# A change to a kernel

A Trainium2 kernel in Tile. Each change is traced through the code before it is run; then its result is given, and at the end why.

## The inputs

From the reference program:

~~~python
kernel_name = 'mk_decoder_preln_d1_seqx_r4_c10cc1'
~~~

The reference program's inputs, by name, type and shape:

~~~text
x: float32 [2, 512, 1024]
pos_BxS: int32 [2, 512]
ctx_1024: float32 [2, 1024, 256]
L0_attn_q_weight: float32 [1024, 1024]
L0_attn_q_scale: float32 [1024]
L0_attn_k_weight: float32 [256, 1024]
L0_attn_k_scale: float32 [256]
L0_attn_v_weight: float32 [256, 1024]
L0_attn_v_scale: float32 [256]
L0_attn_o_weight: float32 [1024, 1024]
L0_attn_o_scale: float32 [1024]
L0_xattn_attn_read_w: float32 [256, 3, 4]
L0_xattn_attn_read_g: float32 [768]
L0_xattn_attn_read_b: float32 [768]
L0_xattn_qkv_w: float32 [3, 256, 256]
L0_xattn_attn_wod_w: float32 [264, 256]
L0_xattn_attn_wab_w: float32 [112, 256]
L0_xattn_attn_wab_b: float32 [112]
L0_xattn_attn_du_w: float32 [256, 8]
L0_xattn_attn_du_b: float32 [256]
L0_xattn_mlp_read_w: float32 [256, 2, 4]
L0_xattn_mlp_read_g: float32 [512]
L0_xattn_mlp_read_b: float32 [512]
L0_xattn_mlp_wod_w: float32 [264, 1024]
L0_xattn_mlp_wab_w: float32 [112, 1024]
L0_xattn_mlp_wab_b: float32 [112]
L0_xattn_mlp_du_w: float32 [256, 8]
L0_xattn_mlp_du_b: float32 [256]
L0_ffn_gate: float32 [8, 16]
L0_ffn_kernel: float32 [1024, 1024]
L0_ffn_bias: float32 [1024]
L0_ffn_lora_A: float32 [16, 32, 1024]
L0_ffn_lora_B: float32 [16, 1024, 32]
L0_ffn_lora_A_shared: float32 [32, 1024]
L0_ffn_lora_B_shared: float32 [1024, 32]
~~~

## The kernel

This version passes the check below. Parts that the changes do not touch are left out, as marked.

~~~python
import math
from contextlib import ExitStack
import numpy as np
import concourse.bass as bass
import concourse.tile as tile
from concourse import mybir
from concourse.masks import make_identity
from concourse._compat import with_exitstack
F32 = mybir.dt.float32
BF16 = mybir.dt.bfloat16
I32 = mybir.dt.int32
AF = mybir.ActivationFunctionType
ALU = mybir.AluOpType
AX = mybir.AxisListType
P = 128
NB = 2
S = 512
NT = S // P
D = 1024
ND = D // P
H = 256
NOUT = H + 112 + 8
EPS = 1e-5
TWO_PI = 2.0 * math.pi
def _head_bits(v, bits):
    m, e = math.frexp(v)
# ... lines 27 to 51 stand in the diff
        e = ctx.enter_context
        self.cp = e(tc.tile_pool(name="const", bufs=1))
        self.sb = e(tc.tile_pool(name="sb", bufs=1))
        self.ps = e(tc.tile_pool(name="ps", bufs=1, space=bass.MemoryType.PSUM))
        dram = e(tc.tile_pool(name="dram", bufs=1, space=bass.MemoryType.DRAM))
        self.kept = [[dram.tile([P, D], F32, name=f"kept{b}{q}") for q in range(NT)] for b in range(NB)]
        self.turn = 0
        self.n = 0
    def _name(self, what):
# ... lines 61 to 71 stand in the diff
        return self.sb.tile(shape, F32, tag=tag, name=self._name(tag), bufs=bufs)
    def const(self, shape, what, dtype=F32, tag=None):
        return self.cp.tile(shape, dtype, tag=tag or what, name=what)
    def bank(self, shape, dtype=F32):
# ... lines 76 to 97 stand in the diff
        self.tc.keep_in_program_order(self.nc.sync.dma_start(out=dst, in_=src))
    def exp_and_log(self):
        self.tc.keep_in_program_order(
            self.nc.scalar.preload_act_table_set("natural_log_exp_and_others")
        )
    def constants(self):
        nc = self.nc
        self.ident = self.const([P, P], "ident")
        make_identity(nc, self.ident)
        self.ident16 = self.const([P, P], "ident16", BF16)
        nc.vector.tensor_copy(self.ident16, self.ident)
        self.ones = self.const([P, P], "ones")
        nc.gpsimd.memset(self.ones, 1.0)
        self.ones16 = self.const([P, P], "ones16", BF16)
# ... lines 112 to 121 left out
        self.parts = [self.const([P, NT, 4, 32], f"parts{i}", BF16) for i in range(2)]
# ... lines 123 to 128 left out
        nc.vector.tensor_reduce(
            self.eye, self.ident.rearrange("p (j r) -> p r j", j=4), AX.X, ALU.add
        )
    def nan_to_num(self, dst, y):
        nc = self.nc
        m = self.row(list(y.shape), I32)
        nc.gpsimd.tensor_scalar(m, y, 0.0, 0.0, ALU.mult, ALU.is_equal)
        nc.gpsimd.tensor_scalar(dst, y, 1e6, -1e6, ALU.min, ALU.max)
        nc.vector.scalar_tensor_tensor(dst, y, 0.0, dst, ALU.max, ALU.min)
        nc.vector.copy_predicated(dst, m, y)
    def statistics(self, parts, n=1):
        nc = self.nc
        mv = self.small([P, n, 2], f"mv{n}")
        for o in range(n):
# ... lines 143 to 163 stand in the diff
            self.evacuate(dst[:, 4 * g : 4 * g + 4, :], self.transposes(src, g))
    def addends(self, d, src):
        nc = self.nc
        rest = self.row(list(src.shape))
        nc.scalar.copy(d[0], src)
        nc.vector.tensor_tensor(rest, src, d[0], ALU.subtract)
        nc.scalar.copy(d[1], rest)
        nc.gpsimd.tensor_tensor(d[2], rest, d[1], ALU.subtract)
# ... lines 172 to 178 stand in the diff
    def maxima(self, q, k, causal, done, before):
        nc = self.nc
        mx = self.small([P, NT, 4], "mx")
        for qt in range(NT):
            nk = (qt + 1) * P if causal else S
            s = self.scores(
                lambda j: q(j, qt * P, (qt + 1) * P), lambda j: k(j, 0, nk), slice(0, nk), not causal
            )
# ... lines 187 to 193 stand in the diff
            yield nk / 512 * 1.1 + 0.1
            t = next(before, None)
            if t is not None:
                yield t
        parts = self.parts[self.flip]
        self.flip = 1 - self.flip
        rest = self.small([P, NT, 4], "rest")
        nc.vector.tensor_scalar(parts[:, :, :, 0], mx, -1.0, None, ALU.mult)
        nc.vector.scalar_tensor_tensor(rest, mx, -1.0, parts[:, :, :, 0], ALU.mult, ALU.subtract)
        nc.vector.tensor_copy(parts[:, :, :, 1], rest)
        nc.vector.tensor_tensor(parts[:, :, :, 2], rest, parts[:, :, :, 1], ALU.subtract)
# ... lines 205 to 211 stand in the diff
            yield 0.4
        return turned()
    def attend(self, dst, q, k, v, shift, scale, causal, before):
        nc = self.nc
        out = self.bank([P, S])
        def probabilities(kt):
            q0 = kt * P if causal else 0
            s = self.scores(
                lambda j: k(j, kt * P, (kt + 1) * P), lambda j: q(j, q0, S), slice(q0, S), False
# ... lines 221 to 233 stand in the diff
            for pr in range(2):
                nc.scalar.activation(p[:, 2 * pr : 2 * pr + 2, q0:], s[pr][:, :, q0:], AF.Exp, scale=scale)
            return p
        width = [1 - kt / NT if causal else 1 for kt in range(NT)]
        p = probabilities(0)
        yield 1.6
        for kt in range(NT):
            if kt + 1 < NT:
                later = probabilities(kt + 1)
# ... lines 243 to 258 stand in the diff
        nc.scalar.copy(av, out)
        return self.finish(dst, av, None if causal else held)
    def finish(self, dst, av, added):
        nc = self.nc
        yield 0.0
        if added is None:
            sums, at = av, 16
# ... lines 266 to 272 stand in the diff
            nc.scalar.copy(sums, t)
# ... lines 274 to 280 stand in the diff
        )
        wide = self.row([P, NT, 4, 32])
        nc.vector.tensor_copy(wide, inv.unsqueeze(3).to_broadcast([P, NT, 4, 32]))
# ... lines 284 to 290 stand in the diff
        yield 0.5
    def binary_weights(self, w, dst, chunk, first):
        nc = self.nc
# ... lines 294 to 332 stand in the diff
        kv = self.slab([P, 2, 2, S])
        v = kv[:, 1].rearrange("p a (c d) -> p (a c) d", d=H)
        self.qkv[b] = (qs, kv, v)
        def features(dst, cols, col):
            t = self.bank([P, S])
            yield from self.accumulating(
                t, [(cols(i), xt[n][:, i, :]) for i in range(ND) for n in range(3)], 0.217
            )
            y = self.row([P, S])
            nc.scalar.activation(y, t, AF.Copy, scale=self.cs[:, col : col + 1])
            self.nan_to_num(dst, y)
        wq, wkv = w
        for c in range(2):
            yield from features(kv[:, 0, c, :], lambda i: wkv[:, i, c * P : (c + 1) * P], 8 + c)
        for q0 in range(0, NT, 2):
            t = self.bank([P, 2, H])
            for q in (q0, q0 + 1):
                yield from self.accumulating(
                    t[:, q - q0, :],
                    [(xt[n][:, i, q * P : (q + 1) * P], wkv[:, i, H:]) for i in range(ND) for n in range(3)],
                    0.11,
                )
            y = self.row([P, 2 * H])
            nc.vector.tensor_tensor(
                y.rearrange("p (a b) -> p a b", a=2), t,
                self.cv.unsqueeze(1).to_broadcast([P, 2, H]), ALU.mult,
            )
            self.nan_to_num(v[:, q0 : q0 + 2, :].rearrange("p a b -> p (a b)"), y)
        for c in range(8):
            yield from features(
                qs[c // 4][:, c % 4, :], lambda i: wq[c // 4][:, i, (c % 4) * P : (c % 4 + 1) * P], c
            )
# ... lines 365 to 375 left out
    def maxima_1(self, b):
        self.shifts[b] = []
        later = self.group(b, 0)
        left = iter(())
        for g in range(8):
            q, k, _ = later
            if g < 7:
                later = self.group(b, g + 1)
            left = yield from self.maxima(q, k, False, self.shifts[b], left)
        yield from left
    def attention_1(self, b):
        nc = self.nc
        at = [self.slab([P, ND, S], BF16) for _ in range(3)]
        self.at[b] = at
        later = self.group(b, 0)
        left = iter(())
        for g in range(8):
            def normalised(av, inv, g=g):
                nc.vector.tensor_tensor(av, av, inv, ALU.mult)
                self.addends([d[:, g, :] for d in at], av)
            q, k, v = later
            if g < 7:
                later = self.group(b, g + 1)
            left = yield from self.attend(
                normalised, q, k, v, self.shifts[b][g], 1.0 / math.sqrt(32.0), False, left
            )
# ... lines 402 to 420 stand in the diff
                yield from self.accumulating(
                    t,
                    [(at[n][:, i, q * P : (q + 1) * P], self.wo[h][:, i, :]) for i in range(ND) for n in range(3)],
                    0.217,
                )
                y = self.row([P, 512])
# ... lines 427 to 435 stand in the diff
        nc, a = self.nc, self.a
        T = NB * NT
        pos = self.const([P, T], "pos", I32)
        self.load(pos, a["pos"])
        work = self.page([P, D])
        used = 0
        def taken(*shape):
            nonlocal used
            n = math.prod(shape)
            used += n
            t = work[:, used - n : used]
            return t if len(shape) == 1 else t.rearrange("p (a b) -> p a b", b=shape[1])
# ... lines 448 to 458 left out
        N = T * 8
# ... lines 460 to 465 left out
        parts = taken(3, N)
        n = taken(3, N)
        high, low = n[:, 0, :], n[:, 1, :]
# ... lines 469 to 501 left out
    def rotation_table(self, b):
        nc = self.nc
        toks = slice(b * NT, (b + 1) * NT)
        sin, cos, neg = (self.sincos[:, i, :].rearrange("p (t f) -> p t f", f=8)[:, toks, :] for i in range(3))
        table = self.slab([P, 3, S])
        for kind, rows in enumerate(((cos, cos, neg, sin), (cos, cos, cos, cos), (neg, sin, neg, sin))):
            pat = self.row([P, NT, 4, 4, 8])
            for i, what in enumerate(rows):
                nc.gpsimd.tensor_copy(pat[:, :, :, i, :], what.unsqueeze(2).to_broadcast([P, NT, 4, 8]))
            pat = pat.rearrange("p t s i f -> p (t s i f)")
            self.evacuate(table[:, kind, :].rearrange("p (t n) -> p t n", n=P), self.transposes(pat, 0))
            yield 0.5
        self.table[b] = table
# ... lines 515 to 542 stand in the diff
                o = dst(c)[:, q * P : (q + 1) * P]
                if self.turn % 2:
                    nc.vector.tensor_scalar(
                        o, t[:, i, :], gb[:, 0, c : c + 1], gb[:, 1, c : c + 1], ALU.mult, ALU.add
                    )
                else:
                    nc.scalar.activation(
                        o, t[:, i, :], AF.Identity, scale=gb[:, 0, c : c + 1], bias=gb[:, 1, c : c + 1]
                    )
            yield 0.12 * m
    def state_weights(self):
        a = self.a
        self.wr1 = self.const([P, 8, 96], "read1", tag="read")
        self.load(self.wr1, a["read1"])
        self.gb1 = self.const([P, 2, 6], "gain1")
        self.load(self.gb1, a["gain1"])
    def state_inputs(self, b):
# ... lines 560 to 573 stand in the diff
        v = self.slab([P, NT, 512])
        for kind, (y, dst) in enumerate(((ys[0], qq), (ys[1], kk), (ys[1], None))):
            w = self.page([P, 2, 512])
            self.load(w, self.a["proj"][:, kind])
            for g in range(4):
                t = self.bank([P, S])
                self.accumulate(t, [(w[:, i, g * P : (g + 1) * P], y[:, i, :]) for i in range(2)])
                to = self.row([P, S]) if dst is None else dst[:, g, :]
                nc.vector.tensor_tensor(to, t, table[:, kind, :], ALU.mult)
                if dst is None:
                    nc.gpsimd.tensor_tensor(kk[:, g, :], kk[:, g, :], to, ALU.add)
                yield 1.7
        w = self.page([P, 2, 512])
# ... lines 587 to 601 left out
    def maxima_2(self, b):
        self.shifts[b] = []
        left = iter(())
        for g in range(4):
            q, k, _ = self.state[b][g]
            left = yield from self.maxima(q, k, True, self.shifts[b], left)
        yield from left
    def attention_2(self, b):
        at = self.slab([P, 4, S])
        self.at[b] = at
        left = iter(())
        for g in range(4):
            q, k, v = self.state[b][g]
            left = yield from self.attend(
                lambda av, inv, g=g: self.nc.vector.tensor_tensor(at[:, g, :], av, inv, ALU.mult),
                q, k, v, self.shifts[b][g], 0.25, True, left,
            )
        yield from left
    def write_weights(self, n, nk):
        a = self.a
        w = [self.slab([P, 4, NOUT]) for _ in range(nk // 4)]
        for i, t in enumerate(w):
            self.load(t, a[f"write{n}"][:, 4 * i : 4 * i + 4])
        if n not in self.small_weights:
            bias = self.const([P, 112], f"bias{n}")
            self.load(bias, a[f"bias{n}"].partition_broadcast(P))
            du = self.const([9, H], f"du{n}")
            self.load(du, a[f"du{n}"])
            self.small_weights[n] = bias, du
        return w, *self.small_weights[n]
    def write_all(self, b, y, nk, weights):
        nc = self.nc
        w, bias, du = weights
        t = self.bank([8, S])
        yield from self.accumulating(t, [(w[i // 4][:, i % 4, H + 112 :], y(i)) for i in range(nk)], 0.856, 2)
        low = self.row([9, S])
        nc.gpsimd.memset(low, 1.0)
        nc.vector.tensor_copy(low[0:8, :], t)
        for q in range(NT):
            toks = slice(q * P, (q + 1) * P)
            t = self.bank([P, 512])
            yield from self.accumulating(
# ... lines 644 to 650 stand in the diff
            nc.scalar.copy(z[:, :H], td)
            nc.vector.tensor_tensor(z[:, H:], t[:, H : H + 48], bias[:, :48], ALU.add)
            nc.vector.tensor_tensor(o[:, H:], t[:, H + 48 : H + 112], bias[:, 48:], ALU.add)
            yield 0.5
            e = self.row([P, H + 48])
            u = self.row([P, H + 48])
            nc.vector.scalar_tensor_tensor(e, z, -1.0, z, ALU.mult, ALU.min)
            nc.scalar.activation(e, e, AF.Exp)
            nc.vector.tensor_scalar(u, e, 1.0, None, ALU.add)
            nc.vector.scalar_tensor_tensor(e, u, -1.0, e, ALU.add, ALU.subtract)
            nc.scalar.activation(u, u, AF.Ln)
            nc.gpsimd.tensor_tensor(u, u, e, ALU.subtract)
            nc.vector.scalar_tensor_tensor(z, z, 0.0, u, ALU.max, ALU.add)
            g = self.small([P, 48], "g")
            nc.vector.tensor_scalar(g, z[:, H:], EPS, None, ALU.add)
            nc.vector.reciprocal(g, g)
            nc.vector.tensor_tensor(g, g, o[:, H : H + 48], ALU.mult)
            self.write(self.tokens(b, q), z[:, :H], z[:, H:], o[:, :H], g, o[:, H + 48 :])
    def write(self, hs, delta, spa, out, g, bskip):
# ... lines 670 to 683 left out
        nc.vector.scalar_tensor_tensor(
# ... lines 685 to 689 left out
            ALU.mult,
        )
        nc.gpsimd.tensor_tensor(n3, n3, out.unsqueeze(2).to_broadcast([P, H, 3]), ALU.mult)
        nc.vector.tensor_tensor(m3, m3, hs[:, :, 0:3], ALU.mult)
        nc.vector.tensor_tensor(hs[:, :, 0:3], m3, n3, ALU.subtract)
        k = self.row([P, H])
        nc.gpsimd.tensor_tensor(
            k.rearrange("p (s r) -> p s r", s=16),
            delta.rearrange("p (s r) -> p s r", s=16),
            bskip.unsqueeze(1).to_broadcast([P, 16, 16]),
            ALU.mult,
        )
        nc.gpsimd.tensor_tensor(k, k, out, ALU.mult)
# ... lines 703 to 713 stand in the diff
        self.load(self.wr2, a["read2"])
        self.gb2 = self.const([P, 2, 4], "gain2")
        self.load(self.gb2, a["gain2"])
# ... lines 717 to 739 stand in the diff
        nc = self.nc
        mt = self.mt[b]
        if b == 0:
            self.w2 = self.write_weights(2, ND)
        yield from self.write_all(b, lambda i: mt[i // 4][:, i % 4, :], ND, self.w2)
        for q in range(NT):
            xs = self.tokens(b, q)
            kept = self.page([P, D])
            self.load(kept, self.kept[b][q][:, :])
            nc.gpsimd.tensor_tensor(xs, xs, kept, ALU.add)
    def factors(self):
        nc, a = self.nc, self.a
        gate = self.const([P, 4, 8], "gate")
# ... lines 753 to 779 left out
        self.be = self.slab([P, 2, D])
        for b in range(2):
            for h in range(2):
# ... lines 783 to 790 left out
                self.evacuate(self.be[:, b, h * 512 : (h + 1) * 512], t)
                yield 3.4
    def dense_weights(self):
        nc, a = self.nc, self.a
        sa = self.page([P, D])
        self.load(sa, a["shared_A"])
        sbt = self.page([P, D])
        self.load(sbt, a["shared_B"])
        self.wk = []
        for h in range(2):
            for g in range(2):
# ... lines 802 to 813 stand in the diff
        self.load(self.bias, a["bias"].partition_broadcast(P))
# ... lines 815 to 832 stand in the diff
                )
        axe = self.row([P, P])
        nc.vector.tensor_copy(axe, t)
        yield 3.6
        for q in range(NT):
            toks = slice(q * P, (q + 1) * P)
            slot = slice(32 * q, 32 * q + 32)
            t = self.pair()
            for h in range(2):
                cols = slice(h * 512, (h + 1) * 512)
                yield from self.accumulating(
                    t[:, h, :],
                    [(xt[i // 4][:, i % 4, toks], self.wk[2 * h + i // 4][:, i % 4, :]) for i in range(ND)]
                    + [(axe[slot, :], self.be[slot, b, cols])],
                    0.86, 3,
                )
            y = self.page([P, D])
            nc.vector.tensor_tensor(
                y.rearrange("p (h n) -> p h n", h=2), t, self.tokens(b, q).rearrange("p (h n) -> p h n", h=2), ALU.add
            )
            self.load(self.out[b * S + q * P : b * S + (q + 1) * P, :], y)
    def build(self):
        a = self.a
# ... lines 856 to 903 stand in the diff
    Kernel(ctx, tc, a, out).build()
def _columns(v):
    return v.reshape(-1, P).T
def _rows(w):
    return w.reshape(-1, P, w.shape[1]).transpose(1, 0, 2)
def _read_blocks(w):
    o = w.shape[1]
    blocks = np.zeros((8, 32, 4, o, 32), w.dtype)
# ... lines 912 to 914 left out
def _slots(w, order):
    halves = w.reshape(16, 2, 8, H)
    slots = np.zeros((16, 4, 8, H), w.dtype)
# ... lines 918 to 928 left out
def _layout(inputs):
    g = {k: np.asarray(v) for k, v in inputs.items()}
    at, xa, ff = "L0_attn_", "L0_xattn_", "L0_ffn_"
# ... lines 932 to 967 left out
def kernel(**inputs):
# ... lines 969 to 971 left out
    arrays, args = {}, {}
    for name, v in _layout(inputs).items():
        arrays[f"in_{name}_dram"] = v
        args[name] = nc.dram_tensor(
# ... lines 976 to 982 left out
~~~

## The check

Each version is built for the chip and then run in the instruction-level simulator with its race detector on. The run must end, and the outputs must be finite and agree with the reference within bounds. A version can fail by a data race, a semaphore race, a deadlock, NaN or inf, wrong values, a read of memory that it has not written, or a refusal by the build. The simulator fills memory that was never written with NaN and refuses most reads of bytes that still belong to an earlier tile. Tile gives a tile its slot at its first write; tiles of one tag take their slots in the order in which the code first writes them, while other ready work may be reordered; a deadlock over slots is found when the kernel is built.

## Change 1, to the kernel above

~~~diff
--- before.py
+++ after.py
@@ -27,25 +27,46 @@
     return math.ldexp(math.trunc(m * 2.0**bits), e - bits)
 def _centred(v):
     return v - TWO_PI * round(v / TWO_PI)
-def weave(main, side, share):
+def beside(main, side, share):
     due = 0.0
     for t in main:
+        yield t
         due += t * share
         while side is not None and due > 0:
             t = next(side, None)
             if t is None:
                 side = None
             else:
+                yield t
                 due -= t
     if side is not None:
-        run(side)
-def run(*streams):
-    for stream in streams:
-        for _ in stream:
-            pass
+        yield from side
+def until(stream, spent):
+    while spent > 0:
+        t = next(stream)
+        spent -= t
+        yield t
+def weave(main, side, share):
+    run(beside(main, side, share))
+def run(stream):
+    for _ in stream:
+        pass
 def chain(*streams):
     for stream in streams:
         yield from stream
+def staggered(streams, behind=1):
+    waiting, going = list(streams), []
+    turn = 0
+    while waiting or going:
+        if waiting and turn % behind == 0:
+            going.append(waiting.pop(0))
+        turn += 1
+        for stream in list(going):
+            t = next(stream, None)
+            if t is None:
+                going.remove(stream)
+            else:
+                yield t
 class Kernel:
     def __init__(self, ctx, tc, a, out):
         self.tc, self.nc, self.a, self.out = tc, tc.nc, a, out
@@ -61,11 +82,11 @@
         self.n += 1
         return f"{what}_{self.n}"
     def slab(self, shape, dtype=F32):
-        return self.sb.tile(shape, dtype, tag="slab", name=self._name("slab"), bufs=13)
-    def probs(self, shape):
-        return self.sb.tile(shape, F32, tag="probs", name=self._name("probs"), bufs=4)
+        return self.sb.tile(shape, dtype, tag="slab", name=self._name("slab"), bufs=12)
+    def probs(self, shape, dtype=F32):
+        return self.sb.tile(shape, dtype, tag="probs", name=self._name("probs"), bufs=4)
     def page(self, shape):
-        return self.sb.tile(shape, F32, tag="page", name=self._name("page"), bufs=6)
+        return self.sb.tile(shape, F32, tag="page", name=self._name("page"), bufs=8)
     def row(self, shape, dtype=F32):
         return self.sb.tile(shape, dtype, tag="row", name=self._name("row"), bufs=10)
     def small(self, shape, tag, bufs=4):
@@ -76,22 +97,24 @@
         return self.ps.tile(shape, dtype, tag="bank", name=self._name("bank"), bufs=2)
     def pair(self):
         return self.ps.tile([P, 2, 512], F32, tag="pair", name=self._name("pair"), bufs=3)
-    def evacuate(self, dst, src):
+    def mm(self, *args, **kw):
+        self.tc.keep_in_program_order(self.nc.tensor.matmul(*args, **kw))
+    def turn_block(self, dst, src, ident):
+        self.tc.keep_in_program_order(self.nc.tensor.transpose(dst, src, ident))
+    def evacuate(self, dst, src, by=None):
         self.turn += 1
-        if self.turn % 2:
+        if by == "vector" or by is None and self.turn % 2:
             self.nc.vector.tensor_copy(dst, src)
         else:
             self.nc.scalar.copy(dst, src)
-    def accumulate(self, dst, pairs, pinned=False):
+    def accumulate(self, dst, pairs):
         last = len(pairs) - 1
         for i, (l, r) in enumerate(pairs):
-            m = self.nc.tensor.matmul(dst, lhsT=l, rhs=r, start=i == 0, stop=i == last)
-            if pinned and i == 0:
-                self.tc.keep_in_program_order(m)
+            self.mm(dst, lhsT=l, rhs=r, start=i == 0, stop=i == last)
     def accumulating(self, dst, pairs, each, step=8):
         last = len(pairs) - 1
         for i, (l, r) in enumerate(pairs):
-            self.nc.tensor.matmul(dst, lhsT=l, rhs=r, start=i == 0, stop=i == last)
+            self.mm(dst, lhsT=l, rhs=r, start=i == 0, stop=i == last)
             if (i + 1) % step == 0 or i == last:
                 yield each * (i % step + 1)
     def load(self, dst, src):
@@ -143,21 +166,20 @@
             st = self.small([P, 2, 6], "st")
             for i, piece in enumerate(parts[o]):
                 nc.vector.bn_stats(st[:, i, :], piece)
-            nc.vector.bn_aggr(mv[:, o, :], st)
+            nc.vector.bn_aggr(mv[:, o, :], st[:, : len(parts[o])])
         r = self.small([P, n], f"rstd{n}")
         nc.scalar.activation(r, mv[:, :, 1], AF.Ln, bias=self.eps)
         nc.scalar.activation(r, r, AF.Exp, scale=-0.5)
         return mv, r
     def normalised(self, x):
         mv, r = self.statistics([[x[:, :512], x[:, 512:]]])
-        xn = self.page([P, D])
-        self.nc.vector.tensor_scalar(xn, x, mv[:, 0, 0:1], r, ALU.subtract, ALU.mult)
-        return xn, mv, r
+        self.nc.vector.tensor_scalar(x, x, mv[:, 0, 0:1], r, ALU.subtract, ALU.mult)
+        return mv, r
     def transposes(self, src, g):
         t = self.bank([P, 4, P])
         for i in range(4):
             c = 4 * g + i
-            self.nc.tensor.transpose(t[:, i, :], src[:, c * P : (c + 1) * P], self.ident)
+            self.turn_block(t[:, i, :], src[:, c * P : (c + 1) * P], self.ident)
         return t
     def transposed(self, dst, src):
         for g in range(2):
@@ -172,7 +194,7 @@
     def scores(self, lhs, rhs, width, stop):
         s = [self.pair() for _ in range(2)]
         for j in (2, 0, 1, 3):
-            self.nc.tensor.matmul(
+            self.mm(
                 s[j // 2][:, j % 2, width], lhsT=lhs(j), rhs=rhs(j), start=True, stop=stop
             )
         return s
@@ -187,7 +209,7 @@
             for pr in range(2):
                 if causal:
                     for jj in range(2):
-                        nc.tensor.matmul(
+                        self.mm(
                             s[pr][:, jj, qt * P : nk], lhsT=self.ident16, rhs=self.late[0], start=False, stop=True
                         )
                 nc.vector.tensor_reduce(mx[:, qt, 2 * pr : 2 * pr + 2], s[pr][:, :, :nk], AX.X, ALU.max)
@@ -205,7 +227,7 @@
         def turned():
             t = self.bank([P, NT, P], BF16)
             for qt in range(NT):
-                nc.tensor.transpose(t[:, qt, :], parts[:, qt].rearrange("p j i -> p (j i)"), self.ident16)
+                self.turn_block(t[:, qt, :], parts[:, qt].rearrange("p j i -> p (j i)"), self.ident16)
             shift = self.sb.tile([P, S], BF16, tag="shift", name=self._name("shift"), bufs=8)
             nc.scalar.copy(shift, t.rearrange("p a b -> p (a b)"))
             done.append(shift)
@@ -221,13 +243,13 @@
             )
             for j in range(4):
                 if causal:
-                    nc.tensor.matmul(
+                    self.mm(
                         s[j // 2][:, j % 2, q0 : q0 + P], lhsT=self.ident16, rhs=self.late[1],
                         start=False, stop=False,
                     )
             for j in range(4):
                 r = slice(32 * j, 32 * j + 3)
-                nc.tensor.matmul(
+                self.mm(
                     s[j // 2][:, j % 2, q0:], lhsT=self.ones16[r, :], rhs=shift[r, q0:], start=False, stop=True
                 )
             p = self.probs([P, 4, S])
@@ -243,16 +265,16 @@
                 yield 1.6 * width[kt + 1]
             q0 = kt * P if causal else 0
             for j in range(4):
-                nc.tensor.matmul(
+                self.mm(
                     out[32 * j : 32 * j + 32, q0:], lhsT=v(kt, j), rhs=p[:, j, q0:],
                     start=kt == 0, stop=kt == NT - 1,
                 )
+            yield 1.1 * width[kt]
+            t = next(before, None)
             if not causal and kt:
                 nc.vector.tensor_tensor(p, held, p, ALU.add)
             held = p
-            yield 1.1 * width[kt]
             p = later
-            t = next(before, None)
             if t is not None:
                 yield t
         av = self.row([P, S])
@@ -266,7 +288,7 @@
         else:
             t = self.bank([P, S])
             for j in range(4):
-                nc.tensor.matmul(
+                self.mm(
                     t[32 * j : 32 * j + 32, :], lhsT=self.ones[:, :32], rhs=added[:, j, :], start=True, stop=True
                 )
             sums, at = self.row([P, S]), 0
@@ -274,7 +296,7 @@
             yield 1.1
         t = self.bank([P, S])
         for qt in range(NT):
-            nc.tensor.transpose(t[:, qt * P : (qt + 1) * P], sums[:, qt * P : (qt + 1) * P], self.ident)
+            self.turn_block(t[:, qt * P : (qt + 1) * P], sums[:, qt * P : (qt + 1) * P], self.ident)
         inv = self.small([P, NT, 4], "inv")
         nc.vector.reciprocal(
             inv, t.rearrange("p (a j i) -> p a j i", a=NT, i=32)[:, :, :, at]
@@ -284,7 +306,7 @@
         yield 0.5
         t = self.bank([P, S])
         for qt in range(NT):
-            nc.tensor.transpose(
+            self.turn_block(
                 t[:, qt * P : (qt + 1) * P], wide[:, qt].rearrange("p j i -> p (j i)"), self.ident
             )
         dst(av, t)
@@ -294,39 +316,45 @@
         col = slice(first + chunk, first + chunk + 1)
         wn = self.page([P, D])
         self.load(wn, w[chunk * P : (chunk + 1) * P, :])
-        nc.vector.tensor_reduce(self.mean[:, col], wn, AX.X, ALU.add, apply_absolute_value=True)
+        if first == 12:
+            ab = self.row([P, D], BF16)
+            nc.scalar.activation(ab, wn, AF.Abs, accum_out=self.mean[:, col])
+        else:
+            nc.vector.tensor_reduce(self.mean[:, col], wn, AX.X, ALU.add, apply_absolute_value=True)
         nc.vector.tensor_scalar(self.mean[:, col], self.mean[:, col], 1.0 / D, 1e-8, ALU.mult, ALU.max)
         inv = self.small([P, 1], "inv_mean")
         nc.vector.reciprocal(inv, self.mean[:, col])
         sg = self.row([P, D], BF16)
         nc.scalar.activation(sg, wn, AF.Sign, scale=inv)
         nc.vector.tensor_tensor(self.cs[:, col], self.mean[:, col], self.wscale[:, col], ALU.mult)
+        yield 0.3
         t = self.bank([P, ND, P], BF16)
         for i in range(ND):
-            nc.tensor.transpose(t[:, i, :], sg[:, i * P : (i + 1) * P], self.ident16)
-        self.evacuate(dst, t)
+            self.turn_block(t[:, i, :], sg[:, i * P : (i + 1) * P], self.ident16)
+        self.evacuate(dst, t, by="scalar" if first == 12 else None)
+        yield 0.6
     def scale_rows(self, dst, first, n):
-        nc = self.nc
         for g in range(0, n, 4):
             m = min(4, n - g)
             t = self.bank([P, 4, P])
             for i in range(m):
                 dg = self.row([P, P])
                 c = first + g + i
-                nc.vector.tensor_scalar(dg, self.ident, self.cs[:, c : c + 1], None, ALU.mult)
-                nc.tensor.matmul(t[:, i, :], lhsT=self.ones, rhs=dg, start=True, stop=True)
+                self.nc.vector.tensor_scalar(dg, self.ident, self.cs[:, c : c + 1], None, ALU.mult)
+                self.mm(t[:, i, :], lhsT=self.ones, rhs=dg, start=True, stop=True)
             self.evacuate(dst[:, g * P : (g + m) * P], t[:, :m, :].rearrange("p a b -> p (a b)"))
-    def split_inputs(self, b):
-        xt = [self.slab([P, ND, S], BF16) for _ in range(3)]
-        for q in range(NT):
+            yield 0.3 * m
+    def split_inputs(self, b, xt):
+        def tile_of(q):
             x = self.page([P, D])
             self.load(x, self.a["x"][b * S + q * P : b * S + (q + 1) * P, :])
-            xn, _, _ = self.normalised(x)
+            self.normalised(x)
+            yield 0.5
             for g in range(2):
-                t = self.transposes(xn, g)
+                t = self.transposes(x, g)
                 self.addends([d[:, 4 * g : 4 * g + 4, q * P : (q + 1) * P] for d in xt], t)
-            yield 1.1
-        return xt
+                yield 0.5
+        return staggered([tile_of(q) for q in range(NT)])
     def projections(self, b, xt, w):
         nc = self.nc
         qs = [self.slab([P, 4, S]) for _ in range(2)]
@@ -402,19 +430,20 @@
         yield from left
     def output_weights(self):
         self.wo = [self.slab([P, ND, 512], BF16) for _ in range(2)]
-        for c in range(8):
-            self.binary_weights(self.a["o_weight"], self.wo[c // 4][:, :, (c % 4) * P : (c % 4 + 1) * P], c, 12)
-            yield 0.8
+        yield from staggered(
+            [
+                self.binary_weights(self.a["o_weight"], self.wo[c // 4][:, :, (c % 4) * P : (c % 4 + 1) * P], c, 12)
+                for c in range(8)
+            ]
+        )
         self.co = self.const([P, D], "co")
-        self.scale_rows(self.co, 12, 8)
-        yield 2.0
+        yield from self.scale_rows(self.co, 12, 8)
     def output_1(self, b):
         nc = self.nc
         at = self.at[b]
-        self.x[b] = [self.slab([P, 2, D]) for _ in range(2)]
         for q in range(NT):
-            self.load(self.tokens(b, q), self.a["x"][b * S + q * P : b * S + (q + 1) * P, :])
-        for q in range(NT):
+            x = self.page([P, D])
+            self.load(x, self.a["x"][b * S + q * P : b * S + (q + 1) * P, :])
             for h in range(2):
                 cols = slice(h * 512, (h + 1) * 512)
                 t = self.bank([P, 512])
@@ -427,9 +456,8 @@
                 nc.vector.tensor_tensor(y, t, self.co[:, cols], ALU.mult)
                 clean = self.row([P, 512])
                 self.nan_to_num(clean, y)
-                xs = self.tokens(b, q)[:, cols]
-                nc.gpsimd.tensor_tensor(xs, xs, clean, ALU.add)
-            self.load(self.kept[b][q][:, :], self.tokens(b, q))
+                nc.gpsimd.tensor_tensor(x[:, cols], x[:, cols], clean, ALU.add)
+            self.load(self.kept[b][q][:, :], x)
     def tokens(self, b, q):
         return self.x[b][q // 2][:, q % 2, :]
     def rotations(self):
@@ -515,28 +543,35 @@
     def read(self, x, w, gb, nout, dst, q):
         nc = self.nc
         xt = self.page([P, ND, P])
-        self.transposed(xt, x)
-        yield 1.0
+        for g in range(2):
+            self.evacuate(xt[:, 4 * g : 4 * g + 4, :], self.transposes(x, g))
+            yield 0.5
         n = nout * 32
-        t = self.pair()
-        for c in range(8):
-            at = c % 4 * n
-            nc.tensor.matmul(t[:, c // 4, at : at + n], lhsT=xt[:, c, :], rhs=w[:, c, :], start=True, stop=True)
-        ts = [t[:, h, : 4 * n].rearrange("p (c o h) -> p c o h", c=4, o=nout) for h in range(2)]
-        mv, rstd = self.statistics([[t[:, :, o, :] for t in ts] for o in range(nout)], nout)
-        yield 2.2
         yn = self.page([P, nout, 2, 4, 32])
+        for h in range(2):
+            t = self.bank([P, 4, nout, 32])
+            for c in range(4):
+                self.mm(
+                    t[:, c].rearrange("p o h -> p (o h)"), lhsT=xt[:, 4 * h + c, :], rhs=w[:, 4 * h + c, :],
+                    start=True, stop=True,
+                )
+            for o in range(nout):
+                self.evacuate(yn[:, o, h], t[:, :, o, :])
+            yield n / 128 * 1.0
+        rows = [yn[:, o].rearrange("p a c h -> p (a c h)") for o in range(nout)]
+        mv, rstd = self.statistics([[r] for r in rows], nout)
         for o in range(nout):
-            for h in range(2):
-                nc.vector.tensor_scalar(
-                    yn[:, o, h], ts[h][:, :, o, :], mv[:, o, 0:1], rstd[:, o : o + 1], ALU.subtract, ALU.mult
-                )
+            nc.vector.tensor_scalar(
+                rows[o], rows[o], mv[:, o, 0:1], rstd[:, o : o + 1], ALU.subtract, ALU.mult
+            )
+        yield 0.5
+        yield 0.5
         yn = yn.rearrange("p o a c h -> p (o a c h)")
         for g in range(0, 2 * nout, 4):
             m = min(4, 2 * nout - g)
             t = self.bank([P, 4, P])
             for i in range(m):
-                nc.tensor.transpose(t[:, i, :], yn[:, (g + i) * P : (g + i + 1) * P], self.ident)
+                self.turn_block(t[:, i, :], yn[:, (g + i) * P : (g + i + 1) * P], self.ident)
             for i in range(m):
                 c = g + i
                 self.turn += 1
@@ -560,14 +595,18 @@
         nc = self.nc
         yield from self.rotation_table(b)
         ys = [self.page([P, 2, S]) for _ in range(3)]
-        self.norm[b] = []
-        for q in range(NT):
-            xn, mv, r = self.normalised(self.tokens(b, q))
+        self.norm[b] = {}
+        def tile_of(q):
+            x = self.page([P, D])
+            self.load(x, self.kept[b][q][:, :])
+            mv, r = self.normalised(x)
             keep = self.small([P, 2], "norm", bufs=8)
             nc.vector.tensor_copy(keep[:, 1:2], r)
             nc.vector.tensor_scalar(keep[:, 0:1], mv[:, 0, 0:1], r, -1.0, ALU.mult, ALU.mult)
-            self.norm[b].append(keep)
-            yield from self.read(xn, self.wr1, self.gb1, 3, lambda c: ys[c // 2][:, c % 2, :], q)
+            self.norm[b][q] = keep
+            yield 0.5
+            yield from self.read(x, self.wr1, self.gb1, 3, lambda c: ys[c // 2][:, c % 2, :], q)
+        yield from staggered([tile_of(q) for q in range(NT)], 4)
         table = self.table[b]
         qq = self.slab([P, 4, S])
         kk = self.slab([P, 4, S])
@@ -644,7 +683,7 @@
                 t[:, : H + 112], [(y(i)[:, toks], w[i // 4][:, i % 4, : H + 112]) for i in range(nk)], 0.62, 4
             )
             td = self.bank([P, H])
-            nc.tensor.matmul(td, lhsT=low[:, toks], rhs=du, start=True, stop=True)
+            self.mm(td, lhsT=low[:, toks], rhs=du, start=True, stop=True)
             z = self.row([P, H + 48])
             o = self.row([P, H + 64])
             nc.scalar.copy(o[:, :H], t[:, :H])
@@ -703,11 +742,14 @@
         nc.gpsimd.tensor_tensor(hs[:, :, 3], hs[:, :, 3], k, ALU.add)
     def write_1(self, b):
         nc = self.nc
+        self.x[b] = [self.slab([P, 2, D]) for _ in range(2)]
+        weights = self.write_weights(1, 4)
         for q in range(NT):
             keep = self.norm[b][q]
             xs = self.tokens(b, q)
+            self.load(xs, self.kept[b][q][:, :])
             nc.scalar.activation(xs, xs, AF.Identity, scale=keep[:, 1:2], bias=keep[:, 0:1])
-        yield from self.write_all(b, lambda i: self.at[b][:, i, :], 4, self.write_weights(1, 4))
+        yield from self.write_all(b, lambda i: self.at[b][:, i, :], 4, weights)
     def mlp_weights(self):
         a = self.a
         self.wr2 = self.const([P, 8, 64], "read2", tag="read")
@@ -717,23 +759,27 @@
     def mlp_inputs(self, b):
         if b == 0:
             self.mlp_weights()
-        gu = self.gu[b] = self.slab([P, 4, S])
-        for q in range(NT):
-            yield from self.read(self.tokens(b, q), self.wr2, self.gb2, 2, lambda c: gu[:, c, :], q)
+        gu = self.gu[b] = [self.page([P, 2, S]) for _ in range(2)]
+        yield from staggered(
+            [
+                self.read(self.tokens(b, q), self.wr2, self.gb2, 2, lambda c: gu[c // 2][:, c % 2, :], q)
+                for q in range(NT)
+            ],
+            4,
+        )
     def mlp(self, b):
         nc = self.nc
         gu = self.gu[b]
-        mt = self.mt[b] = [self.slab([P, 4, S]) for _ in range(2)]
+        mt = self.mt[b] = [(self.slab if b else self.probs)([P, 4, S]) for _ in range(2)]
         for c in range(ND):
             cx = self.row([P, 4, P])
             self.load(cx, self.a["ctx"][:, :, c * P : (c + 1) * P])
-            tg = self.bank([P, S])
-            self.accumulate(tg, [(cx[:, i, :], gu[:, i, :]) for i in range(2)], pinned=True)
-            tu = self.bank([P, S])
-            self.accumulate(tu, [(cx[:, 2 + i, :], gu[:, 2 + i, :]) for i in range(2)])
+            t = self.pair()
+            for h in range(2):
+                self.accumulate(t[:, h, :], [(cx[:, 2 * h + i, :], gu[h][:, i, :]) for i in range(2)])
             sg = self.row([P, S])
-            nc.scalar.activation(sg, tg, AF.Silu)
-            nc.vector.tensor_tensor(mt[c // 4][:, c % 4, :], tu, sg, ALU.mult)
+            nc.scalar.activation(sg, t[:, 0, :], AF.Silu)
+            nc.vector.tensor_tensor(mt[c // 4][:, c % 4, :], t[:, 1, :], sg, ALU.mult)
             yield 3.4
         self.exp_and_log()
     def write_2(self, b):
@@ -802,12 +848,16 @@
                 cols = slice(h * 512, (h + 1) * 512)
                 w = self.probs([P, 4, 512])
                 self.load(w, a["kernel"][g * 512 : (g + 1) * 512, cols].rearrange("(i p) o -> p i o", p=P))
+                t = [self.pair() for _ in range(2)]
                 for j in range(4):
                     r = slice(32 * j, 32 * j + 32)
                     i = 4 * g + j
-                    t = self.bank([P, 512])
-                    nc.tensor.matmul(t, lhsT=sa[r, i * P : (i + 1) * P], rhs=sbt[r, cols], start=True, stop=True)
-                    nc.vector.tensor_tensor(w[:, j, :], t, w[:, j, :], ALU.add)
+                    self.mm(
+                        t[j // 2][:, j % 2, :], lhsT=sa[r, i * P : (i + 1) * P], rhs=sbt[r, cols], start=True, stop=True
+                    )
+                for k in range(2):
+                    wp = w[:, 2 * k : 2 * k + 2, :]
+                    nc.vector.tensor_tensor(wp, t[k], wp, ALU.add)
                 self.wk.append(w)
                 yield 1.8
         self.bias = self.page([P, D])
@@ -815,18 +865,22 @@
     def dense(self, b):
         nc = self.nc
         xt = [self.slab([P, 4, S]) for _ in range(2)]
-        for q in range(NT):
+        def tile_of(q):
             xs = self.tokens(b, q)
-            xn, _, _ = self.normalised(xs)
+            mv, r = self.statistics([[xs[:, :512], xs[:, 512:]]])
+            xn = self.page([P, D])
+            nc.vector.tensor_scalar(xn, xs, mv[:, 0, 0:1], r, ALU.subtract, ALU.mult)
+            nc.gpsimd.tensor_tensor(xs, xs, self.bias, ALU.add)
+            yield 0.5
             for g in range(2):
                 self.evacuate(xt[g][:, :, q * P : (q + 1) * P], self.transposes(xn, g))
-            nc.gpsimd.tensor_tensor(xs, xs, self.bias, ALU.add)
-            yield 1.0
+                yield 0.5
+        yield from staggered([tile_of(q) for q in range(NT)])
         t = self.bank([P, P])
         for i in range(ND):
             for q in range(NT):
                 r = (NT * b + q) * 32
-                nc.tensor.matmul(
+                self.mm(
                     t[32 * q : 32 * q + 32, :],
                     lhsT=self.ae[:, i, r : r + 32], rhs=xt[i // 4][:, i % 4, q * P : (q + 1) * P],
                     start=i == 0, stop=i == ND - 1,
@@ -856,48 +910,51 @@
         self.small_weights = {}
         self.qkv, self.shifts, self.at, self.x = {}, {}, {}, {}
         self.table, self.norm, self.state, self.mt, self.gu = {}, {}, {}, {}, {}
+        self.rotations()
+        self.exp_and_log()
         self.constants()
-        self.exp_and_log()
         self.wscale = self.const([P, 20], "wscale")
         self.load(self.wscale, a["w_scales"])
         self.mean = self.const([P, 20], "mean")
         self.cs = self.const([P, 20], "cs")
-        xt = {}
-        def inputs(b):
-            xt[b] = yield from self.split_inputs(b)
-        run(inputs(0))
+        xt = [[make([P, ND, S], BF16) for _ in range(3)] for make in (self.slab, self.probs)]
         wkv = self.slab([P, ND, 512], BF16)
-        for n, first, at in (("k_weight", 8, 0), ("v_weight", 10, H)):
-            for c in range(2):
+        wq = [self.slab([P, ND, 512], BF16) for _ in range(2)]
+        self.cv = self.const([P, H], "cv")
+        keys = staggered(
+            [
                 self.binary_weights(a[n], wkv[:, :, at + c * P : at + (c + 1) * P], c, first)
-        self.cv = self.const([P, H], "cv")
-        self.scale_rows(self.cv, 10, 2)
-        wq = [self.slab([P, ND, 512], BF16) for _ in range(2)]
-        for c in range(8):
-            self.binary_weights(a["q_weight"], wq[c // 4][:, :, (c % 4) * P : (c % 4 + 1) * P], c, 0)
+                for n, first, at in (("k_weight", 8, 0), ("v_weight", 10, H))
+                for c in range(2)
+            ]
+        )
+        queries = staggered(
+            [
+                self.binary_weights(a["q_weight"], wq[c // 4][:, :, (c % 4) * P : (c % 4 + 1) * P], c, 0)
+                for c in range(8)
+            ]
+        )
+        weave(self.split_inputs(0, xt[0]), chain(keys, self.scale_rows(self.cv, 10, 2)), 0.7)
         w = (wq, wkv)
         first = self.projections(0, xt[0], w)
-        def projecting():
-            yield from first
-            yield from inputs(1)
-            yield from self.projections(1, xt[1], w)
-        spent = 0.0
-        while spent < 28.0:
-            spent += next(first)
-        weave(projecting(), self.maxima_1(0), 0.33)
-        weave(self.attention_1(0), self.output_weights(), 0.1)
-        weave(self.output_1(0), self.maxima_1(1), 0.9)
-        self.rotations()
-        self.exp_and_log()
+        begun = until(first, 28.0)
+        weave(begun, queries, 0.27)
+        maxima = self.maxima_1(0)
+        weave(first, beside(until(maxima, 14.0), self.split_inputs(1, xt[1]), 0.45), 0.6)
+        weave(self.projections(1, xt[1], w), beside(maxima, self.output_weights(), 0.35), 0.6)
+        run(self.attention_1(0))
+        weave(self.output_1(0), self.maxima_1(1), 1.0)
         self.state_weights()
-        weave(self.attention_1(1), self.state_inputs(0), 0.35)
-        weave(self.output_1(1), self.maxima_2(0), 0.3)
-        weave(self.attention_2(0), self.state_inputs(1), 1.2)
-        weave(chain(self.maxima_2(1), self.factors()), self.write_1(0), 0.3)
-        weave(self.attention_2(1), self.mlp_inputs(0), 0.6)
-        weave(self.mlp(0), self.write_1(1), 0.4)
-        weave(self.write_2(0), chain(self.dense_weights(), self.mlp_inputs(1)), 0.8)
-        weave(chain(self.mlp(1), self.write_2(1)), self.dense(0), 1.0)
+        weave(self.attention_1(1), self.state_inputs(0), 0.5)
+        weave(self.output_1(1), self.maxima_2(0), 0.35)
+        weave(self.attention_2(0), self.state_inputs(1), 1.5)
+        weave(beside(self.factors(), self.maxima_2(1), 0.5), self.write_1(0), 0.6)
+        weave(self.attention_2(1), self.mlp_inputs(0), 0.45)
+        weave(self.mlp(0), self.write_1(1), 0.9)
+        weave(self.write_2(0), self.mlp_inputs(1), 0.5)
+        dense = chain(self.dense_weights(), self.dense(0))
+        weave(self.mlp(1), until(dense, 16.0), 0.6)
+        weave(self.write_2(1), dense, 1.0)
         run(self.dense(1))
 @with_exitstack
 def kernel_body(ctx: ExitStack, tc: tile.TileContext, a, out):
~~~

### Trace

1. Hunks in order.
- `beside`, `until`, `staggered` are added; `weave`/`run` are rebuilt on them.
- Pools: `slab` 13 to 12, `page` 6 to 8, `probs` gains a dtype.
- `mm`/`turn_block` put every PE instruction under `keep_in_program_order`; `evacuate` gains `by`.
- `statistics` slices `st`; `normalised` works in place.
- `attend` moves a yield and `next(before, None)` ahead of the `held` add.
- `binary_weights` becomes a generator, with `AF.Abs` and `accum_out` for `first == 12`; `scale_rows` becomes a generator, and `split_inputs` returns a `staggered` one.
- `output_1` keeps x in a page and stores it to `kept`.
- `read` uses two banks and an SBUF `yn`; `state_inputs` reloads `kept`.
- `write_1` allocates `self.x`; `gu` moves to pages, `mt[0]` to probs, and `mlp` to one pair.
- `dense_weights` uses two pairs; `dense` is staggered; `build` is reordered.

2. Does SBUF still fit? The largest slab is `[P, ND, S]` BF16 = 8192 B, or `[P, 4, S]` F32 = 8192 B. A page is 4096 B. The change is -8192 + 2*4096 = 0 bytes. The BF16 probs tile is 8*512*2 = 8192 B, equal to the F32 one. `ab` is 2048 B, the size of a row. PSUM stays at 2 + 3*2 = 8 banks.

3. Slab slots: can 12 be exceeded? xt0 3, wkv/wq 3 and qkv0 3 make 9. xt1 is in probs. In `projections(1)`: w 3, qkv0 3, qkv1 3, wo 2 = 11. In `attention_1(0)`: qkv 6, wo 2, at 3 = 11. In `attention_1(1)` with `state_inputs(0)`: at 3, wo 2, qkv1 3, table, qq, kk = 11; `v` appears to be written only in the later weight step, after the last printed `table` read.
The tail is tightest: x 4, mt1 2, w2 2, `be` 1, dense xt 2 = 11, and `ae` 1 if it is a slab (its allocation is left out), giving 12. The same tally for the old code adds gu, giving 13 of 13. It fits with zero spare.

4. Probs slots. xt1 takes 3 until `projections(1)` ends; `attention_1(0)` starts afterwards. In `attend`, with H the previous group's sum: at kt=1, H, p0, p1 and p2 are 4 tiles. The second `next(before, None)` runs the matmuls reading `added`, releasing H, and the add then releases p0. At kt=2 p1, p2, p3 remain. Moving the add later leaves it before the next `probabilities` call. mt0 takes 2, read last by `write_2(0)`; the four `wk` tiles come later, because `dense` is first advanced in the `mlp(1)` weave.

5. Page slots under `staggered(..., 4)`. One state tile holds x in segments 0–2, xt in 1–4 and yn in 3–8. At turn 7: yn0, xt1, yn1. At turn 8 yn0 has its last read before x2 is allocated. Three pages plus three `ys` make 6 of 8. For `mlp_inputs(1)`: gu 2 and two held across yields are 4, leaving 4 for `write_2(0)`'s temporary tiles, some of whose allocations are left out. The old schedule kept `bias`, xt and yn there, leaving 3 of 6. `split_inputs` holds about three at once, beside one weight page. `mlp(1)` with dense: gu 2, bias 1, up to three xn = 6.

6. Bank slots: can a stream hold a bank over a yield while two more are needed? `attend` holds `out`; `finish` takes one transient bank. The side streams (`read`, projection loops) evacuate before each yield, so 2 suffices. `write_all` holds `t` over yields and adds `td` with no yield in between: 2. Its partner `mlp` now uses `self.pair()`, `read` is transient, and `turned` copies before yielding. The printed part of `factors` evacuates before `yield 3.4`; the rest is left out. `dense`'s `t` is copied to `axe` before its yield. No overflow in the printed part.

7. Pairs: `scores` takes two, `dense_weights` two, `mlp` one, all without a yield while held. `dense` holds one over yields, next to `write_2(1)`, which uses none.

8. Program order as a deadlock source: with live tiles bounded at every point of the printed code order, each release waits only on earlier instructions, so pinning PE adds no cycle there.

9. PSUM hazards in `dense_weights`. K=32 slices at partitions 32j are different row tiles. The Trainium skill warns that two row tiles writing one bank collide. Here `t[j // 2][:, j % 2, :]` gives each j its own 2 KiB bank. In `read`, four single-shot matmuls write disjoint 96-column ranges (4*96*4 = 1536 B) of one bank. Each `start=True` clears bits, not data, as the PSUM page says, and nothing accumulates afterwards.

10. `read` layout. `yn[:, o, h]` is [P,4,32], matching `t[:, :, o, :]`. `rows[o]` is [P,256], one `bn_stats` piece, so `st[:, :1]` covers exactly what was written; the old two-piece calls still slice two.

11. Do reads precede writes in the new weaves? `queries` finishes chunk c at side time 0.9(c+1). Query features start at main time 10.42 + 10.56 = 20.98, when the budget is 0.27*20.98 = 5.66, so chunk 5 is done. Chunk 1 is needed at 26.2, when 7.07 is spent, and the rest is drained before `first` resumes.
`until(first, 28.0)` stops at 29.66. Maxima then advance at about 0.6/1.45 = 0.41 of main: group 1 scores near main 41, with chunk 1 written just after 31.4; group 2 near 54, with chunk 2 after 36.6. `group` itself is left out, but the old schedule also called it this early.
`until` calls `next` directly, so exhaustion would raise. Projections total about 62, maxima far more than 14, dense more than 16.8, so it never runs dry.

12. Data through `kept`. `output_1` stores x plus attention; `state_inputs(b)` and `write_1(b)` load it only after `output_1(b)` has fully run. `write_1` loads `xs` before the in-place `Identity` with scale rstd and bias -mean*rstd, the same values as before. `norm` has 8 buffers for 8 tiles. In `dense`, `xs` gains bias after its statistics and xn are issued, and Tile orders that write after those reads.

13. `AF.Abs` with `accum_out`: the accumulator sums fp32 results along the free dimension, the same quantity as the absolute reduce, and the ScalarE page lists abs as a filler in every table set. The BF16 `ab` is discarded.

14. `rotations()` now precedes `constants()`. The printed part uses only `const`, `load` and `page`; most of its body is left out, so a dependence on a constant cannot be settled here.

15. Weighing: the tightest new place is the tail, 12 slabs of 12, closed by `gu` becoming pages. The riskiest new access is the two-pair write in `dense_weights`, closed by `t[j // 2][:, j % 2, :]`. No printed line yields a fault; remaining doubt lies in left-out lines. The forecast is that it would pass.

Verdict before the run: it passes the check (chance of passing: 80 in 100).

### Result

The version passed the check. It also gave the right result on a Trainium2 chip.

## Why change 1 passed

A near version deadlocked:

~~~text
DeadlockException: Deadlock detected!
Tile probs_1542_7676 (needed by I-7677, InstDMACopy from kernel.py::121) is waiting for a slot of tag 'probs' of pool 'sb' (bufs=4); all of that tag's slots are held by probs_1460_7382, probs_1461_7383, probs_1536_7652, probs_1539_7664.
Tile pair_1547_7691 (needed by I-7694, InstMatmult from kernel.py::101) is waiting for a slot of tag 'pair' of pool 'ps' (bufs=3); all of that tag's slots are held by pair_1543_7678, pair_1544_7679, pair_1546_7690.
If the tiles on a line above must be live at the same time, raise bufs= for their tag or give some of them another tag.
  line 1036, in kernel: with tile.TileContext(nc) as tc:
~~~

From that version to this one:

~~~diff
--- before.py
+++ after.py
@@ -940,20 +940,20 @@
         begun = until(first, 28.0)
         weave(begun, queries, 0.27)
-        weave(
-            chain(first, self.projections(1, xt[1], w)),
-            beside(self.maxima_1(0), chain(self.split_inputs(1, xt[1]), self.output_weights()), 0.35),
-            0.45,
-        )
+        maxima = self.maxima_1(0)
+        weave(first, beside(until(maxima, 14.0), self.split_inputs(1, xt[1]), 0.45), 0.6)
+        weave(self.projections(1, xt[1], w), beside(maxima, self.output_weights(), 0.35), 0.6)
         run(self.attention_1(0))
-        weave(self.output_1(0), self.maxima_1(1), 0.9)
+        weave(self.output_1(0), self.maxima_1(1), 1.0)
         self.state_weights()
         weave(self.attention_1(1), self.state_inputs(0), 0.5)
         weave(self.output_1(1), self.maxima_2(0), 0.35)
-        weave(self.attention_2(0), self.state_inputs(1), 1.2)
-        weave(chain(self.maxima_2(1), self.factors()), self.write_1(0), 0.3)
-        weave(self.attention_2(1), self.mlp_inputs(0), 0.6)
-        weave(self.mlp(0), self.write_1(1), 0.5)
-        weave(self.write_2(0), chain(self.dense_weights(), self.mlp_inputs(1)), 0.8)
-        weave(chain(self.mlp(1), self.write_2(1)), self.dense(0), 1.0)
+        weave(self.attention_2(0), self.state_inputs(1), 1.5)
+        weave(beside(self.factors(), self.maxima_2(1), 0.5), self.write_1(0), 0.6)
+        weave(self.attention_2(1), self.mlp_inputs(0), 0.45)
+        weave(self.mlp(0), self.write_1(1), 0.9)
+        weave(self.write_2(0), self.mlp_inputs(1), 0.5)
+        dense = chain(self.dense_weights(), self.dense(0))
+        weave(self.mlp(1), until(dense, 16.0), 0.6)
+        weave(self.write_2(1), dense, 1.0)
         run(self.dense(1))
 @with_exitstack
~~~

The place most easily broken is the `probs` tag with its four slots. `mt[0]` takes two of them through `(self.slab if b else self.probs)`, and `dense_weights` keeps four more in `self.wk`. `write_2(0)` is the last reader of `mt[0]`, so the third and fourth `w` tiles cannot be written before its last reads of `mt[0]`.

The passing build runs `weave(self.write_2(0), self.mlp_inputs(1), 0.5)` to its end. Only then does it create `dense` and first advance it in `weave(self.mlp(1), until(dense, 16.0), 0.6)`. So every reader of `mt[0]` precedes every `w`.

The near version instead wove `self.write_2(0)` with `chain(self.dense_weights(), self.mlp_inputs(1))`. Its message fits: probs_1460 and probs_1461 are `mt[0]`, the only two late `probs` tiles that the printed code names back to back, and probs_1536 and probs_1539 are the first two `w`, since numbers three apart match one `w` plus two pairs. The DMA I-7677 for probs_1542 waits for `mt[0]`. Pairs 1543 and 1544 wait for the adds into that `w`, 1546 for the add into the fourth `w`, and the matmul I-7694 waits for a pair. `keep_in_program_order` in `mm` puts the remaining `write_2(0)` matmuls behind I-7694, which closes the cycle. The slot wait is from the message; the PE order is from the code.

The trace in hindsight. The forecast was right. Step 4 decided it: "the four wk tiles come later, because dense is first advanced in the mlp(1) weave" is exactly the order that the near version lacked. Step 15 named the slab tail and the pair write as the tight places instead of this one, so the ranking missed where the neighbour broke.

Step 4, which the forecast rests on, is not false. Step 5 miscounts the old schedule: the old `read` reads `xt` for the last time before `yield 2.2` and first writes `yn` after it, so only one of the two was held beside `bias`, leaving 4 of 6 pages and not 3.

Recounted: two `mt[0]` tiles plus four `wk` tiles would need six `probs` slots of four. Steps 5, 6, 11 and 14 leaned on left-out lines (temporary tiles in the write path, `factors`, `group`, the body of `rotations`). The passing build and run settle those doubts for this version, and the separate chip result agrees.

To carry over. When a rescheduling puts tiles of one tag in two generators that are woven together, and PE instructions are pinned to program order, check that no last read of the older tiles waits, by its data or by the pinned order, behind the first write that needs their slots.
